# A change to a kernel

A Trainium2 kernel in Tile. Each change is traced through the code before it is run; then its result is given, and at the end why.

## The inputs

From the reference program:

~~~python
kernel_name = 'mk_gnn_ffn_d2_gnn_r8_e9f0b8'
~~~

The reference program's inputs, by name, type and shape:

~~~text
x: float32 [6250, 256]
src: int32 [100000]
dst: int32 [100000]
edge_weight: float32 [100000]
L0_gnn_W1: float32 [256, 256]
L0_gnn_al1: float32 [2, 128]
L0_gnn_ar1: float32 [2, 128]
L0_gnn_b1: float32 [2, 128]
L0_gnn_W2: float32 [256, 256]
L0_gnn_al2: float32 [1, 256]
L0_gnn_ar2: float32 [1, 256]
L0_gnn_b2: float32 [1, 256]
L0_ffn_Wg: float32 [256, 8]
L0_ffn_bg: float32 [8]
L0_ffn_W1: float32 [8, 256, 512]
L0_ffn_b1: float32 [8, 512]
L0_ffn_W2: float32 [8, 512, 256]
L0_ffn_b2: float32 [8, 256]
L1_gnn_W1: float32 [256, 256]
L1_gnn_b1: float32 [256]
L1_gnn_W2: float32 [256, 256]
L1_gnn_b2: float32 [256]
L1_gnn_gamma: float32 [256]
L1_gnn_beta: float32 [256]
L1_ffn_Wr: float32 [256, 8]
L1_ffn_br: float32 [8]
L1_ffn_W1: float32 [8, 256, 512]
L1_ffn_b1: float32 [8, 512]
L1_ffn_W2: float32 [8, 512, 256]
L1_ffn_b2: float32 [8, 256]
L1_ffn_gamma: float32 [256]
L1_ffn_beta: float32 [256]
~~~

## The kernel

This version passes the check below. Parts that the changes do not touch are left out, as marked.

~~~python
import math
from contextlib import ExitStack
import numpy as np
import concourse.bacc as bacc
import concourse.bass as bass
import concourse.bass_utils as bass_utils
import concourse.tile as tile
from concourse import mybir
from concourse._compat import with_exitstack
from concourse.masks import make_identity
F32 = mybir.dt.float32
BF16 = mybir.dt.bfloat16
I32 = mybir.dt.int32
U32 = mybir.dt.uint32
AF = mybir.ActivationFunctionType
OP = mybir.AluOpType
AX = mybir.AxisListType
PSUM = bass.MemoryType.PSUM
DRAM = bass.MemoryType.DRAM
# ... lines 20 to 25 stand in the diff
KD = D // P
CH = 17
G = CH * P
TB = 4
TG = 7
TL = 5
# ... lines 32 to 36 left out
def network(ctx: ExitStack, tc: tile.TileContext, a, out, n_nodes: int, n_edges: int):
    nc = tc.nc
    NT = a["x"].shape[0] // NP
    NE, _, F = a["L0_ffn_W1"].shape
    KF = F // P
    J = n_edges // G
    MAXI = NT * (J + 1)
    IW = -(-MAXI // 512) * 512
    NG = -(-NT // TG)
    blocks = [(t, min(TB, NT - t)) for t in range(0, NT, TB)]
    const = ctx.enter_context(tc.tile_pool(name="const", bufs=1))
    dram = ctx.enter_context(tc.tile_pool(name="dram", bufs=1, space=DRAM))
    held = ctx.enter_context(tc.tile_pool(name="held", bufs=1))
    identf = const.tile([P, P], F32, name="identf")
# ... lines 51 to 54 left out
    nc.gpsimd.iota(iota_i, pattern=[[1, P]], base=0, channel_multiplier=0)
    iota = const.tile([P, P], F32, name="iota")
# ... lines 57 to 60 left out
    nc.gpsimd.iota(base_i, pattern=[[NP, NT]], base=0, channel_multiplier=0)
    tile_base = const.tile([P, NT], F32, name="tile_base")
    nc.vector.tensor_copy(tile_base, base_i)
    ones = const.tile([P, P], F32, name="ones")
    nc.vector.memset(ones, 1.0)
    eps = const.tile([P, 1], F32, name="eps")
    nc.vector.memset(eps, EPS)
    pidx = const.tile([P, 1], F32, name="pidx")
    diag = const.tile([P, P], F32, name="diag")
    nc.vector.scalar_tensor_tensor(
        diag, identf, 1.0, iota, op0=OP.mult, op1=OP.mult, accum_out=pidx
# ... lines 72 to 76 left out
    blank = held.tile([P, D + 2], F32, name="blank")
# ... lines 78 to 92 left out
    def row_to_all(pool, ap, name):
        n = 1
        for s in ap.shape:
            n *= s
        t = pool.tile([P, n], F32, name=name)
        nc.sync.dma_start(t, bass.AP(tensor=ap.tensor, offset=ap.offset, ap=[[0, P], [1, n]]))
        return t
    def edge_ranges():
        CW = -(-n_edges // P)
        with tc.tile_pool(name="rng", bufs=1) as pool, tc.tile_pool(
            name="rng_ps", bufs=2, space=PSUM
        ) as ps:
# ... lines 105 to 118 left out
            col = pool.tile([NT, 16], F32, name="col")
            c = lambda i: col[:, i : i + 1]
            def to_col(i, lhsT, rhs):
                p = ps.tile([P, 512], F32, name="p")
                nc.tensor.matmul(p[:NT, :1], lhsT, rhs, start=True, stop=True)
                nc.vector.tensor_copy(c(i), p[:NT, :1])
                return c(i)
            after = pool.tile([P, P], F32, name="after")
            nc.vector.memset(after, 0.0)
            nc.vector.tensor_copy(after[:, 0 : P - 1], identf[:, 1:P])
            upto = pool.tile([P, P], F32, name="upto")
# ... lines 130 to 211 left out
            it = pool.tile([NT, IW], F32, name="it")
            nc.vector.tensor_copy(it, ii)
            for w in range(0, IW, 512):
                step = pool.tile([NT, 512], F32, name="step", bufs=2)
# ... lines 216 to 228 left out
                to = pool.tile([1, 512], I32, name="to", bufs=2)
# ... lines 230 to 238 left out
        with tc.tile_pool(name="lst", bufs=2) as pool, tc.tile_pool(
            name="lst_ps", bufs=2, space=PSUM
        ) as ps:
# ... lines 242 to 268 left out
                pt = ps.tile([P, 4, P], F32, name="pt")
# ... lines 270 to 291 left out
    def normalize(pool, outs, ins, keep=None):
        n, p = len(ins), ins[0].shape[0]
        mv = keep if keep is not None else pool.tile([P, TB, 2], F32, name="mv")
        for j, x in enumerate(ins):
            st = pool.tile([P, 6], F32, name="st", bufs=4)
            nc.vector.bn_stats(st[:p], x)
            nc.vector.bn_aggr(mv[:p, j, :], st[:p])
        nc.scalar.activation(mv[:p, :n, 1:2], mv[:p, :n, 1:2], AF.Sqrt, bias=eps[:p])
        nc.vector.reciprocal(mv[:p, :n, 1:2], mv[:p, :n, 1:2])
        for j, (o, x) in enumerate(zip(outs, ins)):
            nc.vector.tensor_scalar(
                o, x, mv[:p, j, 0:1], mv[:p, j, 1:2], op0=OP.subtract, op1=OP.mult
            )
    def transpose_to(xT, ps, ins, func=AF.Copy):
        n, q = len(ins), ins[0].shape[0]
        for k in range(KD):
            pt = ps.tile([P, TB, P], F32, name="pt")
            for j, x in enumerate(ins):
                nc.tensor.transpose(pt[:, j, :q], x[:, k * P : (k + 1) * P], identf[:q, :q])
            nc.scalar.activation(
                xT[:, k, : n * q].rearrange("p (j q) -> p j q", q=q), pt[:, :n, :q], func
            )
# ... lines 314 to 323 left out
                    pr = pool.tile([P, D], F32, name="pr", bufs=2)
# ... lines 325 to 329 left out
    def cur_pools(st):
        return dict(
# ... lines 332 to 337 left out
            acc=st.enter_context(tc.tile_pool(name="e_acc", bufs=1, space=PSUM)),
# ... lines 339 to 355 left out
        for h, (lo, hi) in enumerate(parts):
# ... lines 357 to 376 left out
        own = pl["m"].tile([P, CH, P], F32, name="own")
# ... lines 378 to 512 left out
    def gat_edges(H, table, er, er_d, acc, after):
        d = D // H
        w = gat_width(H)
        HW = CH + 2
        HR = H * HW - 2
# ... lines 518 to 520 left out
        with ExitStack() as st:
            one = st.enter_context(tc.tile_pool(name="one", bufs=1))
            zp = st.enter_context(tc.tile_pool(name="z", bufs=4))
            big = st.enter_context(tc.tile_pool(name="big", bufs=2))
            sml = st.enter_context(tc.tile_pool(name="sml", bufs=3))
            ps = st.enter_context(tc.tile_pool(name="ps", bufs=2, space=PSUM))
# ... lines 527 to 564 left out
                s["pq"] = pq = ps.tile([P, 512], F32, name="pq")
                nc.scalar.copy(pq[:, X : X + CH], dl_all[:, t * CH : (t + 1) * CH])
                nc.scalar.copy(pq[:NP, X + CH : X + CH + 1], pidx[:NP])
                own = big.tile([NP, CH * P], BF16, name="own")
# ... lines 569 to 594 left out
            def cast(t):
                S[t]["wt"] = wt = big.tile([P, CH, NP], F32, name="wt")
                if H > 1:
                    nc.scalar.copy(wt, S[t]["oh"])
            def scores(t):
                s = S[t]
                el, er3 = slots[t % SLOTS], s["er3"]
                nc.scalar.copy(
                    el.rearrange("p (h c) -> p c h", h=H)[:, 1 : 1 + CH, :], s["z"][:, :, w : w + H]
                )
                pt = s["pq"][:HR, 0 : 3 * P]
                for i in range(3):
# ... lines 607 to 620 stand in the diff
                nc.vector.tensor_sub(v[:, 0], v[:, 0], v[:, 1])
                s["ex"] = ex = sml.tile([HR, P], F32, name="ex")
                nc.scalar.activation(ex, v[:, 0], AF.Exp)
            def back(t):
                s = S[t]
                nc.tensor.transpose(s["pq"][:, L : L + HR], s["ex"], identf[:HR, :HR])
            def scale(t):
                s = S[t]
                z, wt, pq = s["z"], s["wt"], s["pq"]
# ... lines 630 to 643 left out
            def add_up(t, c0, c1):
                if t < 0:
                    return
                s = S[t]
                if c0 == 0:
                    s["pacc"] = ps.tile([P, 512], F32, name="pacc", bufs=1)
                for c in range(c0, c1):
                    nc.tensor.matmul(
                        s["pacc"][:NP, 0:w], s["wt"][:, c, :], s["z"][:, c, 0:w],
                        start=(c == 0), stop=(c == CH - 1),
                    )
            def end(t):
                s = S[t]
                nc.vector.scalar_tensor_tensor(
                    s["old"], s["pacc"][:NP, 0:w], keep[:NP, t : t + 1], s["old"],
                    op0=OP.mult, op1=OP.add,
# ... lines 660 to 666 stand in the diff
                    S[t]["z"] = fetch(zp, table, w + H, t)
                    prefetch(t)
                far(0)
                near(0)
                far(1)
                for t in range(NT + 2):
                    here = t < NT
                    p = t - 1 if t <= NT else -1
                    if t + 3 < NT:
                        prefetch(t + 3)
                    if here:
# ... lines 678 to 692 stand in the diff
                        far(t + 2)
                    if t + 3 < NT:
                        S[t + 3]["z"] = fetch(zp, table, w + H, t + 3)
                    if 0 <= t - 2:
                        S[t - 2].clear()
    def mean_edges(table, acc, after):
        w = D + 1
        with ExitStack() as st:
            zp = st.enter_context(tc.tile_pool(name="z", bufs=3))
            big = st.enter_context(tc.tile_pool(name="big", bufs=2))
            sml = st.enter_context(tc.tile_pool(name="sml", bufs=3))
            ps = st.enter_context(tc.tile_pool(name="ps", bufs=2, space=PSUM))
# ... lines 705 to 748 left out
    src_all = lists.tile([P, NT * CH], I32, name="src_all")
    dl_all = lists.tile([P, NT * CH], F32, name="dl_all")
    w_all = lists.tile([P, NT * CH], F32, name="w_all")
    m_all = lists.tile([P, NT, 2], F32, name="m_all")
    table1 = dram.tile([NT * NP, gat_width(2) + 2], F32, name="table1")
    table2 = dram.tile([NT * NP, gat_width(1) + 1], F32, name="table2")
# ... lines 755 to 762 stand in the diff
    sums2 = dram.tile([(NT + TL) * NP + P - NP, gat_width(1)], F32, name="sums2")
    sums3 = dram.tile([(NT + TL) * NP + P - NP, D + 1], F32, name="sums3")
    with tc.tile_pool(name="g1w", bufs=1) as wpool, tc.tile_pool(name="g1", bufs=2) as work, tc.tile_pool(
        name="g1p", bufs=2, space=PSUM
    ) as ps:
# ... lines 768 to 770 left out
        for t0, n in blocks:
            xb = work.tile([NP, TB, D], F32, name="xb", bufs=3)
            nc.scalar.dma_start(xb[:, :n, :], x_in[:, t0 : t0 + n, :])
            normalize(work, [xb[:, j, :] for j in range(n)], [xb[:, j, :] for j in range(n)])
            xT = work.tile([P, KD, TB * NP], F32, name="xT")
            transpose_to(xT, ps, [xb[:, j, :] for j in range(n)])
            rows = work.tile([NP, TB, D + 4], F32, name="rows")
# ... lines 778 to 780 left out
                pz = ps.tile([P, 512], F32, name="pz")
# ... lines 782 to 791 left out
            nc.scalar.dma_start(
                table1[t0 * NP : (t0 + n) * NP, :].rearrange("(j p) w -> p j w", p=NP), rows[:, :n, :]
            )
        none = wpool.tile([NT, 2 * P], BF16, name="none")
        nc.vector.memset(none, 0.0)
        for v, k in ((er1_d, 6), (er2_d, 3)):
            nc.sync.dma_start(
# ... lines 799 to 804 stand in the diff
                blank[:NP, 0 : v.shape[1]].unsqueeze(1).to_broadcast([NP, TL, v.shape[1]]),
            )
            nc.sync.dma_start(v[(NT + TL) * NP :, :], blank[: P - NP, 0 : v.shape[1]])
    gat_general(2, table1, er1, sums1, m_all)
    with tc.tile_pool(name="g2w", bufs=1) as wpool:
        wl = gat_weights(wpool, a["L0_gnn_W2"], a["L0_gnn_al2"], a["L0_gnn_ar2"], 1)
        b1 = row_to_all(wpool, a["L0_gnn_b1"], "b1")
# ... lines 812 to 814 left out
        def after1(t, sums, sml, ps):
            d = D // 2
            v = sums.rearrange("p (h f) -> p h f", h=2)
            rs = sml.tile([NP, 2], F32, name="rs")
# ... lines 819 to 826 left out
            hT = sml.tile([P, KD, NP], F32, name="hT")
            def turn():
                pz = ps.tile([P, 512], F32, name="pz")
                pt = pz[:, 0 : KD * NP].rearrange("p (k q) -> p k q", k=KD)
                for k in range(KD):
                    nc.tensor.transpose(pt[:, k, :], hb[:, k * P : (k + 1) * P], identf[:NP, :NP])
                nc.scalar.activation(hT, pt, AF.Relu)
            def table_rows():
                pz = ps.tile([P, 512], F32, name="pz")
# ... lines 836 to 839 left out
                r = out_rows[t // TL % 2]
                nc.scalar.copy(r[:, t % TL, 1:], pz[:NP, 0 : D + 2])
                if t % TL == TL - 1:
                    t0 = t + 1 - TL
                    to = table2[t0 * NP : (t + 1) * NP, :].rearrange("(j p) w -> p j w", p=NP)
# ... lines 845 to 1093 stand in the diff
    colsum = tail.tile([P, KD, NT], F32, name="colsum")
    with tc.tile_pool(name="f2w", bufs=1) as wpool:
        w1 = wpool.tile([P, KD, D], F32, name="w1")
        w2 = wpool.tile([P, KD, D], F32, name="w2")
        nc.sync.dma_start(w1, a["L1_gnn_W1"].rearrange("(k p) f -> p k f", p=P))
        nc.sync.dma_start(w2, a["L1_gnn_W2"].rearrange("(k p) f -> p k f", p=P))
        b1r = wpool.tile([KD, P], F32, name="b1r")
        nc.sync.dma_start(b1r, a["L1_gnn_b1"].rearrange("(k p) -> k p", p=P))
        b1 = wpool.tile([P, KD], F32, name="b1")
        with tc.tile_pool(name="f2p", bufs=1, space=PSUM) as ps:
            pt = ps.tile([P, P], F32, name="pt")
            nc.tensor.transpose(pt[:, :KD], b1r, identf[:KD, :KD])
            nc.vector.tensor_copy(b1, pt[:, :KD])
        b2 = wpool.tile([1, D], F32, name="b2")
        nc.sync.dma_start(b2, a["L1_gnn_b2"].rearrange("(o d) -> o d", o=1))
        gamma = row_to_all(wpool, a["L1_gnn_gamma"], "gamma")
# ... lines 1110 to 1117 stand in the diff
            def network(sums):
                rs = sml.tile([NP, 1], F32, name="rs")
                nc.vector.tensor_scalar(rs, sums[:, D : D + 1], 1e-6, None, op0=OP.max)
                nc.vector.reciprocal(rs, rs)
                ag = sml.tile([NP, D], F32, name="ag")
                nc.scalar.activation(ag, sums[:, 0:D], AF.Copy, scale=rs)
                pt = ps.tile([P, KD, P], F32, name="pt", bufs=1)
# ... lines 1125 to 1128 left out
                ph = ps.tile([P, KD, P], F32, name="ph", bufs=1)
                hT = sml.tile([P, KD, NP], F32, name="hT")
# ... lines 1131 to 1137 left out
                py = ps.tile([P, 512], F32, name="py", bufs=1)
                nc.tensor.matmul(py[:NP, :D], ones[0:1, :NP], b2, start=True, stop=False)
                for f in range(KD):
                    nc.tensor.matmul(
                        py[:NP, :D], hT[:, f, :], w2[:, f, :], start=False, stop=(f == KD - 1)
                    )
                yb = sml.tile([NP, D], F32, name="yb")
                nc.vector.tensor_add(yb, x4[:, 0:D], py[:NP, :D])
# ... lines 1146 to 1153 stand in the diff
                nc.sync.dma_start(x6_d[rows, :], x6)
            def turn():
                pt = ps.tile([P, KD, P], F32, name="pt", bufs=1)
                for k in range(KD):
                    nc.tensor.transpose(pt[:, k, :NP], x6[:, k * P : (k + 1) * P], identf[:NP, :NP])
                nc.scalar.copy(x6T[:, :, rows], pt[:, :, :NP])
                real = min((t + 1) * NP, n_nodes)
                nc.vector.tensor_reduce(colsum[:, :, t : t + 1], x6T[:, :, t * NP : real], AX.X, OP.add)
# ... lines 1162 to 1164 left out
    with tc.tile_pool(name="f3w", bufs=1) as wpool, tc.tile_pool(name="f3", bufs=2) as work, tc.tile_pool(
        name="f3p", bufs=2, space=PSUM
    ) as ps, tc.tile_pool(name="f3h", bufs=3, space=PSUM) as ps_h:
# ... lines 1168 to 1172 left out
        beta = row_to_all(wpool, a["L1_ffn_beta"], "beta")
# ... lines 1174 to 1176 left out
        py = ps.tile([P, 512], F32, name="py")
# ... lines 1178 to 1192 left out
        nc.vector.tensor_scalar(load, lg, float(n_nodes), None, op0=OP.mult)
# ... lines 1194 to 1202 left out
        top = wpool.tile([1, 8], F32, name="top")
        nc.vector.max(top, lg)
        at = wpool.tile([1, 8], U32, name="at")
        nc.vector.max_index(at, top, lg)
        gate = wpool.tile([1, 2], F32, name="gate")
        nc.vector.tensor_copy(gate, top[:, 0:2])
        softmax(gate, 2, "sm3")
        py = ps.tile([P, 512], F32, name="py")
# ... lines 1211 to 1213 left out
        w1 = wpool.tile([P, 2, KD, F], F32, name="w1")
        w2 = wpool.tile([P, 2, KF, D], F32, name="w2")
        b1 = wpool.tile([P, 2 * KF], F32, name="b1")
        b2 = wpool.tile([1, 2, D], F32, name="b2")
# ... lines 1218 to 1227 left out
            pt = ps.tile([P, 512], F32, name="py")
# ... lines 1229 to 1236 left out
            hT = work.tile([P, 2 * KF, TB * P], F32, name="hT")
            for s in range(2):
                for f in range(KF):
                    ph = ps_h.tile([P, TB * P], F32, name="ph")
# ... lines 1241 to 1247 left out
            yb = work.tile([P, TB, D], F32, name="yb")
# ... lines 1249 to 1254 left out
                py = ps.tile([P, 512], F32, name="py")
# ... lines 1256 to 1275 left out
    src, dst = np.asarray(inputs["src"]), np.asarray(inputs["dst"])
    w = np.asarray(inputs["edge_weight"])
    n, e = x.shape[0], src.shape[0]
    rows = -(-n // NP) * NP
# ... lines 1280 to 1296 left out
~~~

## The check

Each version is built for the chip and then run in the instruction-level simulator with its race detector on. The run must end, and the outputs must be finite and agree with the reference within bounds. A version can fail by a data race, a semaphore race, a deadlock, NaN or inf, wrong values, a read of memory that it has not written, or a refusal by the build. The simulator fills memory that was never written with NaN and refuses most reads of bytes that still belong to an earlier tile. Tile gives a tile its slot at its first write; tiles of one tag take their slots in the order in which the code first writes them, while other ready work may be reordered; a deadlock over slots is found when the kernel is built. The race detector takes semaphore waits and drains, with what follows from them, as order. Queue order serves between TensorE's matmuls and transposes, except in the row-tile case below; on another engine it does not order a compute instruction's write after an earlier compute instruction's read, whatever the distance. It also counts as data races, when nothing orders them, two engines on one PSUM bank and 32-partition quadrant, reads included; two matmuls from different row tiles of one tiling mode into one bank and quadrant; and two Pool instructions in which different Q7 cores both read or both write the same 16 partitions, the cores being counted from each operand's start partition. A wait on an engine's compute instruction covers its earlier compute instructions. Most reads of SBUF or PSUM bytes last written under another tensor's name are refused, padding included.

## Change 1, to the kernel above

~~~diff
--- before.py
+++ after.py
@@ -20,6 +20,7 @@
 SP = mybir.EngineType.SP
 DVE = mybir.EngineType.DVE
 PE = mybir.EngineType.PE
+ACT = mybir.EngineType.Activation
 P = 128
 NP = 125
 D = 256
@@ -607,14 +608,14 @@
                     nc.tensor.transpose(pt[:, i * P : (i + 1) * P], el[:, i : i + HR], identf)
                 E = sml.tile([HR, P], F32, name="E")
                 nc.vector.tensor_reduce(E, er3.rearrange("r i e -> r e i"), AX.X, OP.add)
-                f = sml.tile([HR, 3 * P], F32, name="f")
+                f = sml.tile([HR, 3 * P], F32, name="f", bufs=2)
                 nc.vector.tensor_tensor_scan(f, s["mask"][:, 0 : 3 * P], pt, -BIG, op0=OP.add, op1=OP.max)
-                g = sml.tile([HR, 2 * P], F32, name="g")
+                g = sml.tile([HR, 2 * P], F32, name="g", bufs=2)
                 nc.vector.tensor_tensor_scan(
                     g[:, ::-1], s["mask"][:, 3 * P : P : -1], f[:, 3 * P - 1 : P - 1 : -1], -BIG,
                     op0=OP.add, op1=OP.max,
                 )
-                v = sml.tile([HR, 2, P], F32, name="v")
+                v = sml.tile([HR, 2, P], F32, name="v", bufs=2)
                 nc.vector.tensor_add(v[:, 0], pt[:, P : 2 * P], E)
                 nc.vector.tensor_add(v[:, 1], g[:, 0:P], E)
                 nc.vector.scalar_tensor_tensor(v, v, SLOPE, v, op0=OP.mult, op1=OP.max)
@@ -660,7 +661,7 @@
                 )
                 s["after"] = after(t, s["old"], sml, ps)
             def step(t, i):
-                if 0 <= t < NT:
+                if 0 <= t < NT and S[t]["after"][i]:
                     S[t]["after"][i]()
             with tc.manual_schedule():
                 for t in range(3):
@@ -678,15 +679,20 @@
                         cast(t)
                         scores(t)
                     step(t - 2, 0)
-                    add_up(p, 0, 9)
+                    add_up(p, 0, 4)
+                    step(t - 2, 1)
+                    add_up(p, 4, 8)
                     if here:
                         back(t)
-                    step(t - 2, 1)
-                    add_up(p, 9, CH)
+                    step(t - 2, 2)
+                    add_up(p, 8, 12)
                     if t + 1 < NT:
                         near(t + 1)
+                    step(t - 2, 3)
+                    add_up(p, 12, CH)
                     if here:
                         scale(t)
+                    step(t - 2, 4)
                     if 0 <= p:
                         end(p)
                     if t + 2 < NT:
@@ -755,8 +761,7 @@
     table3 = dram.tile([NT * NP, D + 1], F32, name="table3")
     er1_d = dram.tile([NT, 6, CH + 2, P], BF16, name="er1_d")
     er2_d = dram.tile([NT, 3, CH + 2, P], BF16, name="er2_d")
-    x2_d = dram.tile([NT * NP, D], F32, name="x2_d")
-    x3_d = dram.tile([NT * NP, D], F32, name="x3_d")
+    x2_d = dram.tile([NT * NP + P - NP, D], F32, name="x2_d")
     x5_d = dram.tile([NT * NP, D], F32, name="x5_d")
     x6_d = dram.tile([NT * NP, D], F32, name="x6_d")
     sums1 = dram.tile([(NT + TL) * NP + P - NP, gat_width(2)], F32, name="sums1")
@@ -799,6 +804,7 @@
                 v[:, :, CH:, :].rearrange("t k c e -> t k (c e)"),
                 none.unsqueeze(1).to_broadcast([NT, k, 2 * P]),
             )
+        nc.sync.dma_start(x2_d[NT * NP :, :], blank[: P - NP, 0:D])
         for v in (sums1, sums2, sums3):
             nc.sync.dma_start(
                 v[NT * NP : (NT + TL) * NP, :].rearrange("(j p) w -> p j w", p=NP),
@@ -845,249 +851,299 @@
                     for q in (slice(0, 112), slice(112, NP)):
                         nc.sync.dma_start(to[q], r[q, :, 0 : D + 2])
                     nc.scalar.copy(er2[:NP, t0 : t + 1, :], r[:, :, D + 2 :])
-            return turn, table_rows
+            return turn, None, table_rows, None, None
         gat_edges(2, table1, er1, er1_d, sums1, after1)
     gat_general(1, table2, er2, sums2, m_all)
-    with tc.tile_pool(name="g3w", bufs=1) as wpool:
+    N = NT * NP
+    EC = -(-N // P) + 1
+    NC = 512
+    MB = 2 * N // P + NE
+    assert NE * EC + NE <= NC and MB <= P
+    xn_d = dram.tile([N, D], F32, name="xn_d")
+    y_d = dram.tile([2 * N + NC * P, D], F32, name="y_d")
+    mix = tc.alloc_tile_pool(name="mix", bufs=1, side="right")
+    free = mix.tile([P, NE], F32, name="free")
+    nc.vector.tensor_scalar(free, iota[:, :NE], float(EC * P), None, op0=OP.mult)
+    with tc.tile_pool(name="g3w", bufs=1) as wpool, tc.tile_pool(name="g3p", bufs=1, space=PSUM) as ps_l:
         gb2 = row_to_all(wpool, a["L0_gnn_b2"], "gb2")
-        xbs = []
+        wg = wpool.tile([P, KD, NE], F32, name="wg")
+        nc.sync.dma_start(wg, a["L0_ffn_Wg"].rearrange("(k p) e -> p k e", p=P))
+        bg = wpool.tile([1, NE], F32, name="bg")
+        nc.sync.dma_start(bg, a["L0_ffn_bg"].rearrange("(o e) -> o e", o=1))
+        less = wpool.tile([P, P], F32, name="less")
+        nc.vector.tensor_scalar(less, iota, pidx, None, op0=OP.is_gt)
+        col_i = wpool.tile([P, NE * EC], I32, name="col_i")
+        nc.gpsimd.iota(col_i, pattern=[[P, NE * EC]], base=0, channel_multiplier=0)
+        col_f = wpool.tile([P, NE * EC], F32, name="col_f")
+        nc.vector.tensor_copy(col_f, col_i)
+        node_i = wpool.tile([P, 2, NT], I32, name="node_i")
+        nc.gpsimd.iota(node_i, pattern=[[N, 2], [NP, NT]], base=1, channel_multiplier=1)
+        node = wpool.tile([P, 2, NT], F32, name="node")
+        nc.vector.tensor_copy(node, node_i)
+        listed = ps_l.tile([P, 512], F32, name="listed")
+        batch = {}
         def after2(t, sums, sml, ps):
             if t % TL == 0:
                 xb = sml.tile([NP, TL, D], F32, name="xb", bufs=2)
                 nc.sync.dma_start(xb, x_in[:, t : t + TL, :])
                 nc.vector.tensor_add(xb, xb, gb2[:NP].unsqueeze(1).to_broadcast([NP, TL, D]))
-                xbs.append(xb)
-            xs = xbs[t // TL]
-            xb = xs[:, t % TL, :]
+                batch[t // TL] = xb, sml.tile([NP, TL, D], F32, name="xn", bufs=2)
+            xs, xns = batch[t // TL]
+            x2, xn = xs[:, t % TL, :], xns[:, t % TL, :]
             rs = sml.tile([NP, 1], F32, name="rs")
             nc.vector.tensor_scalar(rs, sums[:, 0:1], 1e-30, None, op0=OP.max)
             nc.vector.reciprocal(rs, rs)
+            xT = sml.tile([P, KD, NP], F32, name="xT", bufs=2)
+            pick = sml.tile([NP, 3, NE], F32, name="pick", bufs=2)
+            low = sml.tile([NP, 2, P], F32, name="low", bufs=2)
+            high = sml.tile([NP, 2, NE * EC], F32, name="high", bufs=1)
+            pz = []
             def add():
-                nc.vector.scalar_tensor_tensor(xb, sums[:, 1:], rs, xb, op0=OP.mult, op1=OP.add)
+                nc.vector.scalar_tensor_tensor(x2, sums[:, 1:], rs, x2, op0=OP.mult, op1=OP.add)
+                st = sml.tile([NP, 6], F32, name="st", bufs=2)
+                mv = sml.tile([NP, 2], F32, name="mv", bufs=2)
+                nc.vector.bn_stats(st, x2)
+                nc.vector.bn_aggr(mv, st)
+                nc.scalar.activation(mv[:, 1:2], mv[:, 1:2], AF.Sqrt, bias=eps[:NP])
+                nc.vector.reciprocal(mv[:, 1:2], mv[:, 1:2])
+                nc.vector.tensor_scalar(xn, x2, mv[:, 0:1], mv[:, 1:2], op0=OP.subtract, op1=OP.mult)
                 if t % TL == TL - 1:
-                    to = x2_d[(t + 1 - TL) * NP : (t + 1) * NP, :].rearrange("(j p) d -> p j d", p=NP)
-                    for q in (slice(0, 112), slice(112, NP)):
-                        nc.sync.dma_start(to[q], xs[q])
-            return add, lambda: None
+                    rows = slice((t + 1 - TL) * NP, (t + 1) * NP)
+                    for to, v in ((x2_d, xs), (xn_d, xns)):
+                        to = to[rows, :].rearrange("(j p) d -> p j d", p=NP)
+                        for q in (slice(0, 112), slice(112, NP)):
+                            nc.sync.dma_start(to[q], v[q])
+            def turn():
+                pz.append(ps.tile([P, 512], F32, name="pz", bufs=1))
+                pt = pz[0][:, 0 : KD * NP].rearrange("p (k q) -> p k q", k=KD)
+                for k in range(KD):
+                    nc.tensor.transpose(pt[:, k, :], xn[:, k * P : (k + 1) * P], identf[:NP, :NP])
+                nc.scalar.copy(xT, pt)
+            def gate():
+                pg = pz[0][:NP, 256 : 256 + NE]
+                for k in range(KD):
+                    nc.tensor.matmul(pg, xT[:, k, :], wg[:, k, :], start=(k == 0), stop=False)
+                nc.tensor.matmul(pg, ones[0:1, :NP], bg, start=False, stop=True)
+                gs = sml.tile([NP, NE], F32, name="gs", bufs=2)
+                nc.scalar.copy(gs, pg)
+                top = sml.tile([NP, 8], F32, name="top", bufs=2)
+                nc.vector.max(top, gs)
+                at = sml.tile([NP, 8], U32, name="at", bufs=2)
+                nc.vector.max_index(at, top, gs)
+                e2 = sml.tile([NP, 2], F32, name="e2", bufs=2)
+                nc.vector.tensor_copy(e2, at[:, 0:2])
+                nc.vector.tensor_tensor(
+                    pick[:, 0:2, :], iota[:NP, :NE].unsqueeze(1).to_broadcast([NP, 2, NE]),
+                    e2.unsqueeze(2).to_broadcast([NP, 2, NE]), OP.is_equal,
+                )
+                nc.vector.tensor_add(pick[:, 2, :], pick[:, 0, :], pick[:, 1, :])
+            def rank():
+                pr = pz[0][:, 272 : 272 + 2 * NE]
+                nc.tensor.matmul(pr[:NP, 0:NE], less[:NP, :NP], pick[:, 2, :], start=True, stop=True)
+                nc.tensor.matmul(pr[:, NE:], ones[:NP, :], pick[:, 2, :], start=True, stop=True)
+                at_row = sml.tile([NP, NE], F32, name="at_row", bufs=2)
+                nc.vector.tensor_add(at_row, free[:NP], pr[:NP, 0:NE])
+                pos = sml.tile([NP, 2], F32, name="pos", bufs=2)
+                for s in range(2):
+                    nc.vector.scalar_tensor_tensor(
+                        pick[:, s, :], pick[:, s, :], 1.0, at_row, op0=OP.mult, op1=OP.mult,
+                        accum_out=pos[:, s : s + 1],
+                    )
+                nc.vector.tensor_add(free, free, pr[:, NE:])
+                within = sml.tile([NP, 2], I32, name="within", bufs=2)
+                nc.vector.tensor_copy(within, pos)
+                nc.vector.tensor_single_scalar(within, within, P - 1, OP.bitwise_and)
+                nc.vector.tensor_sub(pos, pos, within)
+                nc.vector.tensor_tensor(
+                    low, iota[:NP].unsqueeze(1).to_broadcast([NP, 2, P]),
+                    within.unsqueeze(2).to_broadcast([NP, 2, P]), OP.is_equal,
+                )
+                for s in range(2):
+                    nc.vector.tensor_scalar(
+                        high[:, s, :], col_f[:NP], pos[:, s : s + 1], node[:NP, s, t : t + 1],
+                        op0=OP.is_equal, op1=OP.mult,
+                    )
+            def enter():
+                for s in range(2):
+                    nc.tensor.matmul(
+                        listed[:, 0 : NE * EC], low[:, s, :], high[:, s, :],
+                        start=(t + s == 0), stop=(t + s == NT),
+                    )
+            return add, turn, gate, rank, enter
         gat_edges(1, table2, er2, er2_d, sums2, after2)
-    CAP = NT * NP + P
-    MB = 2 * NT * NP // P + NE
-    xs_d = dram.tile([NE * CAP + NE * P, D], F32, name="xs_d")
-    ys_d = dram.tile([MB * P, D], F32, name="ys_d")
-    place = held.tile([NP, NT, 2], I32, name="place")
-    expert = held.tile([NP, NT, 2], F32, name="expert")
-    result = held.tile([NP, NT, 2], I32, name="result")
-    blk_e = held.tile([1, P], I32, name="blk_e")
-    blk_row = held.tile([1, P], I32, name="blk_row")
-    def unordered(inst, group):
-        tc.declare_no_dep(inst.ins, group=group, reason="they write different rows")
-        tc.add_to_no_dep_group(group, inst.ins)
-    with tc.tile_pool(name="f1w", bufs=1) as wpool:
+        found = mix.tile([P, NC], F32, name="found")
+        nc.vector.memset(found[:, NE * EC :], 0.0)
+        nc.vector.tensor_copy(found[:, 0 : NE * EC], listed[:, 0 : NE * EC])
+    with tc.tile_pool(name="f1w", bufs=1) as wpool, tc.tile_pool(name="f1x", bufs=3) as work, tc.tile_pool(
+        name="f1p", bufs=2, space=PSUM
+    ) as ps:
         w1 = wpool.tile([P, NE, KD, F], F32, name="w1")
         w2 = wpool.tile([P, NE, KF, D], F32, name="w2")
         for e in range(NE):
             nc.sync.dma_start(w1[:, e], a["L0_ffn_W1"][e].rearrange("(k p) f -> p k f", p=P))
-            nc.sync.dma_start(w2[:, e], a["L0_ffn_W2"][e].rearrange("(k p) f -> p k f", p=P))
-        with tc.tile_pool(name="f1a", bufs=1) as cpool, tc.tile_pool(name="f1", bufs=2) as work, tc.tile_pool(
-            name="f1p", bufs=2, space=PSUM
-        ) as ps:
-            wg = cpool.tile([P, KD, NE], F32, name="wg")
-            nc.sync.dma_start(wg, a["L0_ffn_Wg"].rearrange("(k p) e -> p k e", p=P))
-            bg = cpool.tile([1, NE], F32, name="bg")
-            nc.sync.dma_start(bg, a["L0_ffn_bg"].rearrange("(o e) -> o e", o=1))
-            less = cpool.tile([P, P], F32, name="less")
-            nc.vector.tensor_scalar(less, iota, pidx, None, op0=OP.is_gt)
-            upto = cpool.tile([P, P], F32, name="upto")
-            nc.vector.tensor_scalar(upto, iota, pidx, None, op0=OP.is_ge)
-            after = cpool.tile([P, P], F32, name="after")
-            nc.vector.memset(after, 0.0)
-            nc.vector.tensor_copy(after[:, 0 : P - 1], identf[:, 1:P])
-            free = cpool.tile([P, NE], F32, name="free")
-            nc.vector.tensor_scalar(free, iota[:, :NE], float(CAP), None, op0=OP.mult)
-            zero = cpool.tile([P, D], F32, name="zero")
-            nc.vector.memset(zero, 0.0)
-            for e in range(NE):
-                i = nc.sync.dma_start(xs_d[NE * CAP + e * P : NE * CAP + (e + 1) * P, :], zero)
-                unordered(i, "xs")
-            for t0, n in blocks:
-                xn = work.tile([NP, TB, D], F32, name="xn", bufs=3)
-                nc.sync.dma_start(
-                    xn[:, :n, :], x2_d[t0 * NP : (t0 + n) * NP, :].rearrange("(j p) d -> p j d", p=NP)
-                )
-                xs = [xn[:, j, :] for j in range(n)]
-                normalize(work, xs, xs)
-                xT = work.tile([P, KD, TB * NP], F32, name="xT")
-                transpose_to(xT, ps, [xn[:, j, :] for j in range(n)])
-                for j in range(n):
-                    pg = ps.tile([P, 512], F32, name="py")
-                    for k in range(KD):
-                        nc.tensor.matmul(
-                            pg[:NP, :NE], xT[:, k, j * NP : (j + 1) * NP], wg[:, k, :], start=(k == 0), stop=False
-                        )
-                    nc.tensor.matmul(pg[:NP, :NE], ones[0:1, :NP], bg, start=False, stop=True)
-                    gs = work.tile([NP, NE], F32, name="gs")
-                    nc.vector.tensor_copy(gs, pg[:NP, :NE])
-                    top = work.tile([NP, 8], F32, name="top")
-                    nc.vector.max(top, gs)
-                    at = work.tile([NP, 8], U32, name="at")
-                    nc.vector.max_index(at, top, gs)
-                    nc.vector.tensor_copy(expert[:, t0 + j, :], at[:, 0:2])
-                    pick = work.tile([NP, 3, NE], F32, name="pick")
-                    for s in range(2):
-                        nc.vector.tensor_scalar(
-                            pick[:, s, :], iota[:NP, :NE], expert[:, t0 + j, s : s + 1], None, op0=OP.is_equal
-                        )
-                    nc.vector.tensor_add(pick[:, 2, :], pick[:, 0, :], pick[:, 1, :])
-                    pr = ps.tile([P, 2, NE], F32, name="pr")
-                    nc.tensor.matmul(pr[:NP, 0, :], less[:NP, :NP], pick[:, 2, :], start=True, stop=True)
-                    nc.tensor.matmul(pr[:, 1, :], ones[:NP, :], pick[:, 2, :], start=True, stop=True)
-                    at_row = work.tile([NP, NE], F32, name="at_row")
-                    nc.vector.tensor_add(at_row, free[:NP], pr[:NP, 0, :])
-                    pos = work.tile([NP, 2], F32, name="pos")
-                    for s in range(2):
-                        nc.vector.scalar_tensor_tensor(
-                            pick[:, s, :], pick[:, s, :], 1.0, at_row, op0=OP.mult, op1=OP.mult,
-                            accum_out=pos[:, s : s + 1],
-                        )
-                    nc.vector.tensor_copy(place[:, t0 + j, :], pos)
-                    nc.vector.tensor_add(free, free, pr[:, 1, :])
-                    for s in range(2):
-                        i = nc.gpsimd.indirect_dma_start(
-                            out=xs_d[:, :],
-                            out_offset=bass.IndirectOffsetOnAxis(ap=place[:, t0 + j, s : s + 1], axis=0),
-                            in_=xn[:, j, :], in_offset=None,
-                        )
-                        unordered(i, "xs")
-            fi = cpool.tile([1, NE], I32, name="fi")
-            nc.vector.tensor_copy(fi, free[0:1, :])
-            for e in range(NE):
-                r = nc.values_load(fi[0:1, e : e + 1], engines=[SP], min_val=0, max_val=NE * CAP,
-                                   skip_runtime_bounds_check_because="it counts rows")
-                i = nc.sync.dma_start(xs_d[bass.ds(r, P), :], zero)
-                unordered(i, "xs")
-            col = cpool.tile([NE, 8], F32, name="col")
-            c = lambda i: col[:, i : i + 1]
-            def to_col(i, lhsT, rhs):
-                p = ps.tile([P, 512], F32, name="py")
-                nc.tensor.matmul(p[:NE, :1], lhsT, rhs, start=True, stop=True)
-                nc.vector.tensor_copy(c(i), p[:NE, :1])
-                return c(i)
-            to_col(0, free, identf[:, 0:1])
-            nc.vector.tensor_scalar(c(1), pidx[:NE], float(CAP), None, op0=OP.mult)
-            nc.vector.tensor_sub(c(0), c(0), c(1))
-            JB = -(-NT * NP // P)
-            jr_i = cpool.tile([NE, JB], I32, name="jr_i")
-            nc.gpsimd.iota(jr_i, pattern=[[P, JB]], base=0, channel_multiplier=0)
-            jr = cpool.tile([NE, JB], F32, name="jr")
-            nc.vector.tensor_copy(jr, jr_i)
-            nc.vector.tensor_scalar(
-                jr, jr, c(0), None, op0=OP.is_lt, op1=OP.add, accum_out=c(2)
-            )
-            to_col(3, upto[:NE, :NE], c(2))
-            nc.vector.tensor_sub(c(4), c(3), c(2))
-            nc.vector.scalar_tensor_tensor(c(4), c(4), -float(P), c(1), op0=OP.mult, op1=OP.add)
+            nc.scalar.dma_start(w2[:, e], a["L0_ffn_W2"][e].rearrange("(k p) f -> p k f", p=P))
+        b1r = wpool.tile([NE * KF, P], F32, name="b1r")
+        nc.sync.dma_start(b1r, a["L0_ffn_b1"].rearrange("e (k p) -> (e k) p", p=P))
+        b2 = row_to_all(wpool, a["L0_ffn_b2"], "b2").rearrange("p (e f) -> p e f", e=NE)
+        pt = ps.tile([P, 512], F32, name="py")
+        nc.tensor.transpose(pt[:, : NE * KF], b1r, identf[: NE * KF, : NE * KF])
+        b1 = wpool.tile([P, NE, KF], F32, name="b1")
+        nc.scalar.copy(b1.rearrange("p e k -> p (e k)"), pt[:, : NE * KF])
+        own_i = wpool.tile([P, NC], I32, name="own_i")
+        nc.gpsimd.iota(own_i, pattern=[[P, NC]], base=2 * N + 1, channel_multiplier=1)
+        own = wpool.tile([P, NC], F32, name="own")
+        nc.vector.tensor_copy(own, own_i)
+        lone = wpool.tile([P, NC], F32, name="lone")
+        nc.vector.tensor_scalar(lone, found, 0.5, None, op0=OP.is_lt)
+        rows = wpool.tile([P, NC, 2], I32, name="rows")
+        nc.vector.tensor_mul(own, own, lone)
+        nc.vector.scalar_tensor_tensor(rows[:, :, 1], found, -1.0, own, op0=OP.add, op1=OP.add)
+        nc.vector.tensor_scalar(lone, found, N + 0.5, float(N), op0=OP.is_gt, op1=OP.mult)
+        nc.vector.tensor_sub(found, found, lone)
+        nc.vector.tensor_scalar(rows[:, :, 0], found, -1.0, 0.0, op0=OP.add, op1=OP.max)
+        upto = wpool.tile([P, P], F32, name="upto")
+        nc.vector.tensor_scalar(upto, iota, pidx, None, op0=OP.is_ge)
+        after = wpool.tile([P, P], F32, name="after")
+        nc.vector.memset(after, 0.0)
+        nc.vector.tensor_copy(after[:, 0 : P - 1], identf[:, 1:P])
+        col = wpool.tile([NE, 8], F32, name="col")
+        c = lambda i: col[:, i : i + 1]
+        def to_col(i, lhsT, rhs):
             p = ps.tile([P, 512], F32, name="py")
-            nc.tensor.matmul(
-                p[:, :NE], c(4).to_broadcast([NE, P]), identf[:NE, :NE], start=True, stop=True
-            )
-            back = cpool.tile([P, NE], F32, name="back")
-            nc.vector.tensor_copy(back, p[:, :NE])
-            yrow = cpool.tile([NP, NT, 2], F32, name="yrow")
-            nc.vector.tensor_copy(yrow, place)
-            less_e = cpool.tile([NP, NT, 2], F32, name="less_e")
-            for e in range(NE):
-                nc.vector.tensor_scalar(
-                    less_e, expert, float(e), back[:NP, e : e + 1], op0=OP.is_equal, op1=OP.mult
-                )
-                nc.vector.tensor_sub(yrow, yrow, less_e)
-            nc.vector.tensor_copy(result, yrow)
-            to_col(5, after[:NE, :NE], c(4))
-            nc.vector.tensor_scalar(
-                c(6), c(3), -float(P), float(NE * CAP), op0=OP.mult, op1=OP.add
-            )
-            nc.vector.scalar_tensor_tensor(
-                c(5), c(6), identf[:NE, NE - 1 : NE], c(5), op0=OP.mult, op1=OP.add
-            )
-            nc.vector.tensor_sub(c(5), c(5), c(4))
-            step = cpool.tile([NE, P], F32, name="step")
-            nc.vector.tensor_scalar(step, iota[:NE, :], c(3), None, op0=OP.is_ge)
-            p = ps.tile([P, 512], F32, name="py")
-            nc.tensor.matmul(p[:1, :P], ones[:NE, 0:1], step, start=True, stop=True)
-            nc.vector.tensor_scalar(blk_e, p[:1, :P], float(NE - 1), None, op0=OP.min)
-            p = ps.tile([P, 512], F32, name="py")
-            nc.tensor.matmul(p[:1, :P], c(5), step, start=True, stop=True)
-            rf = cpool.tile([1, P], F32, name="rf")
-            nc.vector.scalar_tensor_tensor(
-                rf, iota[0:1, :], float(P), p[:1, :P], op0=OP.mult, op1=OP.add
-            )
-            nc.vector.tensor_copy(blk_row, rf)
-        with tc.tile_pool(name="f1b", bufs=1) as cpool, tc.tile_pool(name="f1x", bufs=3) as work, tc.tile_pool(
-            name="f1bp", bufs=2, space=PSUM
-        ) as ps:
-            b1 = row_to_all(cpool, a["L0_ffn_b1"], "b1").rearrange("p (e f) -> p e f", e=NE)
-            b2 = row_to_all(cpool, a["L0_ffn_b2"], "b2").rearrange("p (e f) -> p e f", e=NE)
-            for b in range(MB):
-                r = nc.values_load(blk_row[0:1, b : b + 1], engines=[SP], min_val=0, max_val=NE * (CAP + P) - P,
-                                   skip_runtime_bounds_check_because="it counts rows")
-                e = nc.values_load(blk_e[0:1, b : b + 1], engines=[PE, DVE], min_val=0, max_val=NE - 1,
-                                   skip_runtime_bounds_check_because="it is clamped")
-                one = bass.ds(e, 1)
-                xs = work.tile([P, D], F32, name="xs", bufs=6)
-                nc.sync.dma_start(xs, xs_d[bass.ds(r, P), :])
-                pt = ps.tile([P, KD, P], F32, name="pt")
-                for k in range(KD):
-                    nc.tensor.transpose(pt[:, k, :], xs[:, k * P : (k + 1) * P], identf)
-                xT = work.tile([P, KD, P], F32, name="xT")
-                nc.vector.tensor_copy(xT, pt)
-                ph = ps.tile([P, F], F32, name="ph")
+            nc.tensor.matmul(p[:NE, :1], lhsT, rhs, start=True, stop=True)
+            nc.vector.tensor_copy(c(i), p[:NE, :1])
+            return c(i)
+        to_col(0, free, identf[:, 0:1])
+        nc.vector.tensor_scalar(c(1), pidx[:NE], float(EC * P), None, op0=OP.mult)
+        nc.vector.tensor_sub(c(0), c(0), c(1))
+        jr_i = wpool.tile([NE, EC], I32, name="jr_i")
+        nc.gpsimd.iota(jr_i, pattern=[[P, EC]], base=0, channel_multiplier=0)
+        jr = wpool.tile([NE, EC], F32, name="jr")
+        nc.vector.tensor_copy(jr, jr_i)
+        nc.vector.tensor_scalar(
+            jr, jr, c(0), None, op0=OP.is_lt, op1=OP.add, accum_out=c(2)
+        )
+        to_col(3, upto[:NE, :NE], c(2))
+        nc.vector.tensor_scalar(c(1), pidx[:NE], float(EC), None, op0=OP.mult)
+        nc.vector.tensor_sub(c(4), c(2), c(3))
+        nc.vector.tensor_add(c(4), c(4), c(1))
+        to_col(5, after[:NE, :NE], c(4))
+        nc.vector.tensor_scalar(c(6), c(3), -1.0, float(NE * EC), op0=OP.mult, op1=OP.add)
+        nc.vector.scalar_tensor_tensor(
+            c(5), c(6), identf[:NE, NE - 1 : NE], c(5), op0=OP.mult, op1=OP.add
+        )
+        nc.vector.tensor_sub(c(5), c(5), c(4))
+        step = wpool.tile([NE, P], F32, name="step")
+        nc.vector.tensor_scalar(step, iota[:NE, :], c(3), None, op0=OP.is_ge)
+        p = ps.tile([P, 512], F32, name="py")
+        nc.tensor.matmul(p[:1, :P], ones[:NE, 0:1], step, start=True, stop=True)
+        blk_e = wpool.tile([1, P], I32, name="blk_e")
+        nc.vector.tensor_scalar(blk_e, p[:1, :P], float(NE - 1), None, op0=OP.min)
+        p = ps.tile([P, 512], F32, name="py")
+        nc.tensor.matmul(p[:1, :P], c(5), step, start=True, stop=True)
+        blk_c = wpool.tile([1, P], I32, name="blk_c")
+        nc.vector.tensor_add(blk_c, iota[0:1, :], p[:1, :P])
+        V = [dict() for _ in range(MB)]
+        def collect(b):
+            if b >= MB:
+                return
+            v = V[b]
+            at = nc.values_load(blk_c[0:1, b : b + 1], engines=[DVE], min_val=0, max_val=NC - 1,
+                                skip_runtime_bounds_check_because="it counts columns")
+            v["rows"] = r = work.tile([P, 2], I32, name="r", bufs=8)
+            nc.vector.tensor_copy(r, rows[:, bass.ds(at, 1), :].rearrange("p o k -> p (o k)"))
+            v["x"] = x = work.tile([P, D], F32, name="x", bufs=6)
+            nc.gpsimd.indirect_dma_start(
+                out=x, out_offset=None, in_=xn_d[:, :],
+                in_offset=bass.IndirectOffsetOnAxis(ap=r[:, 0:1], axis=0),
+            )
+        def turn(b):
+            if b >= MB:
+                return
+            v = V[b]
+            pt = ps.tile([P, KD, P], F32, name="pt")
+            for k in range(KD):
+                nc.tensor.transpose(pt[:, k, :], v["x"][:, k * P : (k + 1) * P], identf)
+            v["xT"] = xT = work.tile([P, KD, P], F32, name="xT")
+            nc.vector.tensor_copy(xT, pt)
+            e = nc.values_load(blk_e[0:1, b : b + 1], engines=[PE, ACT, DVE], min_val=0, max_val=NE - 1,
+                               skip_runtime_bounds_check_because="it is clamped")
+            v["one"] = one = bass.ds(e, 1)
+            v["w"] = w = work.tile([P, KD, F], F32, name="w")
+            nc.vector.tensor_copy(w, w1[:, one].rearrange("p o k f -> p (o k) f"))
+        def first(b):
+            v = V[b]
+            one = v["one"]
+            ph = ps.tile([P, KF, P], F32, name="ph")
+            v["hT"] = hT = work.tile([P, KF, P], F32, name="hT")
+            for f in range(KF):
                 for k in range(KD):
                     nc.tensor.matmul(
-                        ph, xT[:, k, :], w1[:, one, k, :].rearrange("p o f -> p (o f)"),
-                        start=(k == 0), stop=(k == KD - 1),
+                        ph[:, f, :], v["w"][:, k, f * P : (f + 1) * P],
+                        v["xT"][:, k, :], start=(k == 0), stop=(k == KD - 1),
                     )
-                h = work.tile([P, F], F32, name="h")
-                nc.vector.tensor_add(h, ph, b1[:, one, :].rearrange("p o f -> p (o f)"))
-                nc.scalar.activation(h, h, AF.Gelu)
-                pq = ps.tile([P, KF, P], F32, name="pq")
-                for f in range(KF):
-                    nc.tensor.transpose(pq[:, f, :], h[:, f * P : (f + 1) * P], identf)
-                hT = work.tile([P, KF, P], F32, name="hT")
-                nc.scalar.copy(hT, pq)
-                py = ps.tile([P, 512], F32, name="py")
-                for f in range(KF):
-                    nc.tensor.matmul(
-                        py[:, :D], hT[:, f, :], w2[:, one, f, :].rearrange("p o f -> p (o f)"),
-                        start=(f == 0), stop=(f == KF - 1),
-                    )
-                y = work.tile([P, D], F32, name="y", bufs=4)
-                nc.vector.tensor_add(y, py[:, :D], b2[:, one, :].rearrange("p o f -> p (o f)"))
-                nc.sync.dma_start(ys_d[b * P : (b + 1) * P, :], y)
+                nc.scalar.activation(
+                    hT[:, f, :], ph[:, f, :], AF.Gelu, bias=b1[:, one, f : f + 1].rearrange("p o f -> p (o f)")
+                )
+        def second(b):
+            if b < 0:
+                return
+            v = V[b]
+            py = ps.tile([P, 512], F32, name="py")
+            for f in range(KF):
+                nc.tensor.matmul(
+                    py[:, :D], v["hT"][:, f, :], w2[:, v["one"], f, :].rearrange("p o f -> p (o f)"),
+                    start=(f == 0), stop=(f == KF - 1),
+                )
+            y = work.tile([P, D], F32, name="y", bufs=4)
+            nc.vector.tensor_add(y, py[:, :D], b2[:, v["one"], :].rearrange("p o f -> p (o f)"))
+            i = nc.gpsimd.indirect_dma_start(
+                out=y_d[:, :], out_offset=bass.IndirectOffsetOnAxis(ap=v["rows"][:, 1:2], axis=0),
+                in_=y, in_offset=None,
+            )
+            tc.declare_no_dep(i.ins, group="y", reason="they write different rows")
+            tc.add_to_no_dep_group("y", i.ins)
+            v.clear()
+        for b in range(4):
+            collect(b)
+        turn(0)
+        for b in range(MB + 1):
+            collect(b + 4)
+            turn(b + 1)
+            if b < MB:
+                first(b)
+            second(b - 1)
+    mix.release()
+    mv3 = held.tile([NP, NT, 2], F32, name="mv3")
     with tc.tile_pool(name="f1c", bufs=2) as work:
-        for t0, n in blocks:
-            yg = work.tile([NP, TB, 2, D], F32, name="yg", bufs=3)
-            for j in range(n):
-                for s in range(2):
-                    nc.gpsimd.indirect_dma_start(
-                        out=yg[:, j, s, :], out_offset=None, in_=ys_d[:, :],
-                        in_offset=bass.IndirectOffsetOnAxis(ap=result[:, t0 + j, s : s + 1], axis=0),
-                    )
-            x2 = work.tile([NP, TB, D], F32, name="x2", bufs=3)
-            nc.sync.dma_start(
-                x2[:, :n, :], x2_d[t0 * NP : (t0 + n) * NP, :].rearrange("(j p) d -> p j d", p=NP)
-            )
-            x3 = [yg[:, j, 0, :] for j in range(n)]
-            for j in range(n):
-                nc.vector.tensor_add(x3[j], yg[:, j, 0, :], yg[:, j, 1, :])
-                nc.vector.tensor_add(x3[j], x3[j], x2[:, j, :])
-            nc.sync.dma_start(
-                x3_d[t0 * NP : (t0 + n) * NP, :].rearrange("(j p) w -> p j w", p=NP), yg[:, :n, 0, :]
-            )
-            rows = work.tile([NP, TB, D + 1], F32, name="rows")
+        for t0 in range(0, NT, TL):
+            lo, hi = t0 * NP, (t0 + TL) * NP
+            v = []
+            for name, src, r0 in (("x2", x2_d, lo), ("ya", y_d, lo), ("yb", y_d, N + lo)):
+                v.append(work.tile([P, TL, D], F32, name=name, bufs=3))
+                nc.sync.dma_start(
+                    v[-1], bass.AP(tensor=src.tensor, offset=src.offset + r0 * D, ap=[[D, P], [NP * D, TL], [1, D]])
+                )
+            x3, ya, yb = (t[:NP] for t in v)
+            nc.vector.tensor_add(x3, x3, ya)
+            nc.vector.tensor_add(x3, x3, yb)
+            rows = work.tile([NP, TL, D + 1], F32, name="rows")
             nc.vector.memset(rows[:, :, D : D + 1], 1.0)
-            normalize(work, [rows[:, j, 0:D] for j in range(n)], x3)
-            nc.sync.dma_start(
-                table3[t0 * NP : (t0 + n) * NP, :].rearrange("(j p) w -> p j w", p=NP), rows[:, :n, :]
-            )
+            mv = mv3[:, t0 : t0 + TL, :]
+            st = work.tile([NP, TL, 6], F32, name="st")
+            for j in range(TL):
+                nc.vector.bn_stats(st[:, j, :], x3[:, j, :])
+                nc.vector.bn_aggr(mv[:, j, :], st[:, j, :])
+            rstd = work.tile([NP, TL, 1], F32, name="rstd")
+            nc.scalar.activation(mv[:, :, 1:2], mv[:, :, 1:2], AF.Sqrt, bias=eps[:NP])
+            nc.vector.reciprocal(rstd, mv[:, :, 1:2])
+            for j in range(TL):
+                nc.vector.tensor_scalar(
+                    rows[:, j, 0:D], x3[:, j, :], mv[:, j, 0:1], rstd[:, j, :], op0=OP.subtract, op1=OP.mult
+                )
+            to = table3[lo:hi, :].rearrange("(j p) w -> p j w", p=NP)
+            for q in (slice(0, 112), slice(112, NP)):
+                nc.sync.dma_start(to[q], rows[q])
     mean_general(table3, sums3)
     tail = ctx.enter_context(tc.tile_pool(name="tail", bufs=1))
     x6T = tail.tile([P, KD, NT * NP], F32, name="x6T")
@@ -1110,8 +1166,6 @@
         beta = row_to_all(wpool, a["L1_gnn_beta"], "beta")
         def after3(t, sml, ps):
             rows = slice(t * NP, (t + 1) * NP)
-            x3 = sml.tile([NP, D], F32, name="x3")
-            nc.sync.dma_start(x3, x3_d[rows, :])
             x4 = sml.tile([NP, D + 1], F32, name="x4")
             nc.sync.dma_start(x4, table3[rows, :])
             x6 = sml.tile([NP, D], F32, name="x6")
@@ -1146,8 +1200,10 @@
                 mv = sml.tile([NP, 1, 2], F32, name="mv1")
                 normalize(sml, [yb], [yb], keep=mv)
                 nc.vector.tensor_mul(yb, yb, gamma[:NP])
-                nc.vector.tensor_add(yb, yb, beta[:NP])
-                nc.vector.tensor_add(yb, yb, x3)
+                nc.vector.scalar_tensor_tensor(yb, yb, mv3[:, t, 0:1], beta[:NP], op0=OP.add, op1=OP.add)
+                nc.vector.scalar_tensor_tensor(
+                    yb, x4[:, 0:D], mv3[:, t, 1:2], yb, op0=OP.mult, op1=OP.add
+                )
                 nc.sync.dma_start(x5_d[rows, :], yb)
                 mv = sml.tile([NP, 1, 2], F32, name="mv2")
                 normalize(sml, [x6], [yb], keep=mv)
~~~

### Trace

1. The diff, hunk by hunk.
- Line 23: adds `ACT`, used in a `values_load`.
- `scores`: tags `f`, `g`, `v` go from 3 slots to 2.
- `step`: skips a `None` entry.
- Schedule: five steps per tile, and `add_up` is cut into 0-4, 4-8, 8-12, 12-17.
- DRAM: `x2_d` grows by 3 rows and `x3_d` goes. The 3 new rows are written from `blank`.
- `after1` returns a 5-tuple.
- `after2` now normalises, gates, ranks and enters nodes. New PSUM: `listed` in pool `g3p`, and `pz` with `bufs=1`. New DRAM: `xn_d`, `y_d`. New SBUF: `free`, `found` in `mix`.
- Expert stage: gathers from `xn_d` by `rows[:, :, 0]` and scatters into `y_d` by `rows[:, :, 1]`. `b1` is transposed and used as a register-indexed bias.
- `f1c`: 128-partition loads from `x2_d` and `y_d`; statistics are kept in `mv3`.
- `after3`: `x3` is rebuilt from `x4` and `mv3`.

2. `f`, `g`, `v` are written and read within one `scores(t)`. `f` is read by the `g` scan, `g` by `tensor_add`, and `v` by the `Exp`. Two slots are enough.

3. Schedule and slots. `add_up` covers c = 0..16 once, with `start=(c == 0)` and `stop` at 16. `after(t)` is called in `end(p)` at trip t+1, and its steps run at trip t+2. For the last tile, NT-1, that is trip NT+1, the final trip of `range(NT + 2)`.
- `pz` (1 slot) is written in `turn` and last read in `rank` of the same trip, before the next `turn`.
- `high` (1 slot) is written in `rank` and read in `enter`. The next tile's `high` is declared earlier, in `end`, but first written one trip later.
- `xb` for batch 1 is loaded at trip 6, while batch 0's last `add` runs at step 0 of trip 6. Two slots hold both.
No cycle appears.

4. PSUM count in the second `gat_edges`: `pq` 2, `pacc` 1, `pz` 1, `listed` 1, which makes 5 of 8 banks. Other tags in lines 527 to 564 are left out, so the total cannot be formed. In `f1p` the tags `py`, `pt`, `ph` with two slots each take 6 banks if `[P, KF, P]` fits a bank. The old `ph` of `[P, F]` was one matmul output, so F ≤ 512 and it fits.

5. Written bits in `pz`. The Trainium skill, "PSUM — Partial Sum Buffer", states that a first matmul clears the bits over the whole bank and its quadrants, but leaves the data.
- The transposes fill columns 0..249.
- `pg` starts at column 256 and completes its group before `rank`.
- Both `pr` matmuls are single with `start=True`, on columns 272..279 and 280..287 for NE = 8. The second clears bits only, so the first result stays readable.
- `listed` has its own bank and one start at t = s = 0. `stop=(t + s == NT)` is true only at t = NT-1, s = 1, the last matmul.
The accumulation is sound.

6. Row tiles and bank sharing. The bias matmul `ones[0:1, :NP]` and the K = 125 matmuls all start at partition 0, so they lie in one row position. `nc.scalar.copy(xT, pt)` against the `pg` matmuls is ordered, because those matmuls read `xT`. `gs` is read by ScalarE before the `pr` matmuls, which depend on `pick` and hence on `gs`. In `first`, the `Gelu` read of `ph[:, f]` and the matmuls into `ph[:, f+1]` share a bank within one tile. Tile serialises same-bank accesses of two engines within a tensor, which closes this.

7. Index arithmetic. `free[e]` starts at e·EC·P, and `pos` is a small exact integer. `within = pos & 127` is computed int32 to int32 in place. `pos - within` matches one `col_f` column, and `low` selects the partition.
- `node` = 1 + p + s·N + t·NP, so `found` holds node+1 for s = 0 and N+node+1 for s = 1. Each position gets one writer, and empty cells are 0.
- Scatter row for a filled cell: `found - 1`, in [0, 2N).
- Scatter row for an empty cell: 2N + p + c·P, at most 2N + 127 + 511·128 = 2N + NC·P − 1, inside `y_d` and unique.
- Gather row: the node, or 0 for an empty cell. All N rows of `xn_d` are written if NT is a multiple of TL, which the existing `x_in[:, t : t + TL, :]` load already needs.

8. Block table. c(2) is the block count n_e and c(3) its inclusive sum. c(4) = e·EC − exclusive sum, and c(4)[0] = 0. Hence `blk_c` = b + c(4)[e] for b in expert e. Past the total T, `blk_c` = NE·EC + (b − T). T ≥ ⌈2N/P⌉, so b − T < NE and the assert keeps the index below NC. These spare columns were memset to 0. T ≤ 2N//P + NE = MB, so every filled block runs and no column runs twice. The no-dependency scatters therefore write distinct rows.

9. The `f1c` loads use `ap=[[D, P], [NP * D, TL], [1, D]]`, 128 rows per tile. The last row read is r0 + 4·125 + 127.
- `x2_d`, last batch: row N+2, covered by the three rows from `blank`.
- `ya`, last batch: rows N..N+2 of `y_d`, which are second choices of nodes 0..2 and are written.
- `yb`, last batch: rows 2N, 2N+1, 2N+2.
Who writes those three rows? They are the empty-cell rows for c = 0, p = 0..2. That cell is empty only if expert 0 has at most p nodes. With 2N choices spread over the experts, expert 0 fills positions 0..2, so those cells scatter to real rows instead. If expert 0 had no nodes, column 0 would never be a block and would not be scattered either. `y_d` gets no fill from `blank`; the diff fills only `x2_d`. So the last `yb` DMA reads three DRAM rows that nothing wrote.

10. Where do those bytes go? They land in partitions 125..127 of `yb`. `x3, ya, yb = (t[:NP] for t in v)` drops them, and no later line reads them, so NaN there would not reach an output. The remaining question is whether the read itself is refused. `y_d` is a new tile of the `bufs=1` pool `dram` with its own tag, and no printed line puts an earlier tile on those bytes. Never-written memory is filled with NaN, and the refusal is described for bytes of an earlier tile or another name. The check also lists a read of unwritten memory as a failure. The author padded `x2_d` for the same overhang, which suggests such reads matter there. `y_d` is written only through indirect scatters over `y_d[:, :]`, and the Trainium skill does not say how such writes are accounted.

11. `mv3` holds the mean and sqrt(var+eps), because the reciprocal goes to `rstd`. In `after3`, x4·std + mean = x3, so `yb + mean + beta + x4·std` equals the old sum. Earlier uses of `x3` in lines left out cannot be checked.

12. New operands. `b1r` has NE·KF ≤ 128 rows, and the transpose output is fp32. The bias `b1[:, one, f : f + 1]` is a `[P, 1]` SBUF pointer with a register offset loaded on `ACT`. `blk_c` is a 4-byte write to SBUF with one PSUM input. Slots for `r` (8), `x` (6), `xT`, `w`, `hT` (3 each) cover the live spans of 6, 4 and 2 blocks. SBUF for `w1` and `w2` is as before, and the total cannot be formed.

13. Weighing. No race, deadlock or wrong value follows from the printed lines. The one certain irregularity is the DMA read of `y_d` rows 2N..2N+2. Those bytes belong to `y_d` itself, and `t[:NP]` discards them before any compute, so the NaN fill is carried without effect. That read is the riskiest access, and a refusal there is the main alternative, ahead of a space refusal. The forecast is a pass.

Verdict before the run: it passes the check (chance of passing: 57 in 100).

### Result

The version produced NaN or inf.

~~~text
NonfiniteError: y_d_9006 has 768 nan elements, 0.46875%
~~~

## Trying a fix

Step 9 found it. The 768 NaN elements are 3 rows of D = 256; 0.46875% makes the read 163840 elements, P·TL rows of D: the last `yb` load of `y_d`, with rows 2N..2N+2 unwritten. Filling them from `blank`, as `x2_d` does, keeps the 128-partition loads.

~~~diff
--- before.py
+++ after.py
@@ -862,4 +862,5 @@
     xn_d = dram.tile([N, D], F32, name="xn_d")
     y_d = dram.tile([2 * N + NC * P, D], F32, name="y_d")
+    nc.sync.dma_start(y_d[2 * N : 2 * N + P - NP, :], blank[: P - NP, 0:D])
     mix = tc.alloc_tile_pool(name="mix", bufs=1, side="right")
     free = mix.tile([P, NE], F32, name="free")
~~~

The fill writes exactly the three missing rows, and `blank` already serves `x2_d` in the same shape. It is outside group "y", so the first scatter should wait for it, and later scatters follow that wait on the Pool queue. No space is added. The remaining risks are how a dependency against the grouped scatters is kept and a later fault that this message hid, in `after3` for instance. Chance of passing: 84 in 100.

The patched version passed the check.

The run confirms that writing rows 2N..2N+2 of `y_d` is enough for this check and that no later fault was hidden behind the message; the patched version was not run on a chip. The patch removes the unwritten read and gives up no part of the change. It only quiets the check: the bytes it writes reach only partitions that `t[:NP]` drops, so every output is the same with or without it. For the check its order is needed: where expert 0's first block has an empty cell at p = 1 or 2, a scatter targets one of the filled rows. Loading only `NP` partitions in `f1c` would also remove the read, but it would give up the 128-partition loads.

## Why change 1 failed

NaN in the DRAM source of a DMA stops the run, even when `t[:NP]` later drops partitions 125..127. The rule comes from the message: it names `y_d`, not an output, so the read itself is tested.

Before the change no load in `f1c` overhung. The `x2_d` load in `f1c` used `rearrange("(j p) d -> p j d", p=NP)`, exactly 125 rows per tile, and the results came by indirect gathers from `ys_d` into `[NP, TB, 2, D]` tiles, at rows that the expert stage had stored.

By the code, no compute reads the three extra partitions and the rows lie inside `y_d`, so the fill alters no output value. The fault is one that the checker objects to.

The trace in hindsight. Step 9 reached the fault with correct numbers: "So the last `yb` DMA reads three DRAM rows that nothing wrote." Steps 10 and 13 then excused it: "discards them before any compute, so the NaN fill is carried without effect." This assumed, unchecked, that NaN counts only when it reaches compute or an output, although the check lists both NaN or inf and a read of unwritten memory as failures.

The printed code pointed the other way: the change pads `x2_d[NT * NP :, :]` from `blank` for the same overhang, and the passing kernel fills `v[(NT + TL) * NP :, :]` from `blank[: P - NP]`. Step 10 noticed the `x2_d` padding and did not follow it; the patched version does for `y_d` what the change did there.

Step 6 has a slip that did not bear on the result: in `nc.scalar.copy(gs, pg)` ScalarE reads `pg` and writes `gs`; it does not read `gs`.

Step 9's "expert 0 fills positions 0..2" depends on the inputs; the message shows that on these inputs all three cells were filled or unvisited.

To carry over. When a change loads 128 partitions from DRAM tiles of 125 rows, compute the last row read for every source and offset, and find the line that writes the overhang rows on all inputs. A DMA that reads unwritten rows fails the check even if those partitions are sliced away afterwards.
